# A change to a kernel

A Trainium2 kernel in raw Bass. Each change is traced through the code before it is run; then its result is given, and at the end why.

## The inputs

From the reference program:

~~~python
kernel_name = 'mk_prb_d1_jaxref_r4_321df6'
_drawn_inputs = setup_inputs
def setup_inputs(seed: int=0):
    np.random.seed(seed)
    _w = jnp.asarray
    def _L0_attn_setup():
        import jax, jax.numpy as jnp
        import numpy as np
        NUM_HEADS = 16
        ROPE_BASE = 10000.0
        def _rotate_half(x):
            half = x.shape[-1] // 2
            x1, x2 = (x[..., :half], x[..., half:])
            return jnp.concatenate((-x2, x1), axis=-1)
        def _rope_cos_sin(seq_len, dim, dtype):
            inv_freq = 1.0 / ROPE_BASE ** (jnp.arange(0, dim, 2, dtype=jnp.float32) / dim)
            t = jnp.arange(seq_len, dtype=jnp.float32)
            freqs = jnp.einsum('i,j->ij', t, inv_freq)
            emb = jnp.concatenate((freqs, freqs), axis=-1)
            return (emb.astype(dtype), None)
        key = jax.random.key(seed)
        k1, k2, k3 = jax.random.split(key, 3)
        B, S, D = (4, 256, 512)
        return {'hidden_states': jax.random.normal(k1, (B, S, D), dtype=jnp.float32), 'w_qkv': jax.random.normal(k2, (3 * D, D), dtype=jnp.float32) * 0.02, 'b_qkv': jax.random.normal(k3, (3 * D,), dtype=jnp.float32) * 0.02}
    _L0_attn_in = _L0_attn_setup()
    def _L0_ffn_setup():
        import jax, jax.numpy as jnp
        import numpy as np
        GROUP_SIZE = 64
        def ternary_quant(w_fp32, g=GROUP_SIZE):
            w = w_fp32.astype(jnp.bfloat16)
            w_g = w.reshape(-1, g)
            scale = jnp.clip(jnp.mean(jnp.abs(w_g), axis=-1, keepdims=True), 1e-08, None)
            q = jnp.clip(jnp.round(w_g / scale), -1, 1)
            w_hat = (q * scale).reshape(w.shape)
            return w + jax.lax.stop_gradient(w_hat - w)
        def rms_norm(x):
            eps = jnp.finfo(x.dtype).eps.astype(jnp.float32)
            xf = x.astype(jnp.float32)
            inv = jax.lax.rsqrt(jnp.mean(xf * xf, axis=-1, keepdims=True) + eps)
            return (xf * inv).astype(x.dtype)
        key = jax.random.key(seed)
        k1, k2, k3 = jax.random.split(key, 3)
        B, S, D = (2, 512, 512)
        H = 4 * D
        x = jax.random.normal(k1, (B, S, D), dtype=jnp.float32).astype(jnp.bfloat16)
        w_gate_up = jax.random.normal(k2, (2 * H, D), dtype=jnp.float32) * 0.02
        w_proj = jax.random.normal(k3, (D, H), dtype=jnp.float32) * 0.02
        return {'x': x, 'w_gate_up': w_gate_up, 'w_proj': w_proj}
    _L0_ffn_in = _L0_ffn_setup()
    _d = {'L0_attn_hidden_states': _L0_attn_in['hidden_states'], 'L0_attn_w_qkv': _L0_attn_in['w_qkv'], 'L0_attn_b_qkv': _L0_attn_in['b_qkv'], 'L0_ffn_w_gate_up': _L0_ffn_in['w_gate_up'], 'L0_ffn_w_proj': _L0_ffn_in['w_proj']}
    _x0 = _d['L0_attn_hidden_states']
    _d['L0_attn_hidden_states'] = jax.random.normal(jax.random.fold_in(jax.random.key(seed), 1), (1, 4096, 512), dtype=_x0.dtype)
    del _x0
    return _d
def setup_inputs(seed=0):
    import zlib
    import numpy as np
    out = dict(_drawn_inputs(seed))
    spreads = {}
    factors = {'L0_attn_w_qkv': 2.983, 'L0_attn_b_qkv': 3.284}
    for name, (base, spread) in spreads.items():
        noise = np.random.default_rng([zlib.crc32(name.encode()), seed]).standard_normal(out[name].shape)
        drawn = base * np.exp(spread * noise) if base else spread * noise
        out[name] = jnp.asarray(drawn.astype(out[name].dtype))
    for name, factor in factors.items():
        out[name] = (out[name] * factor).astype(out[name].dtype)
    return out
~~~

## The kernel

This version passes the check below. Parts that the changes do not touch are left out, as marked.

~~~python
import itertools
from contextlib import ExitStack
import numpy as np
import concourse.bass as bass
from concourse import mybir
ALU = mybir.AluOpType
ACT = mybir.ActivationFunctionType
AX = mybir.AxisListType
F32 = mybir.dt.float32
F32R = mybir.dt.float32r
BF16 = mybir.dt.bfloat16
P = 128
T = 4096
D = 512
HEADS = 16
HD = D // HEADS
HID = 4 * D
G = 512
NG = T // G
TPG = G // P
NT = T // P
KT = D // P
HT = HID // P
QKT = 2 * D // P
QUANT = 2 * HID * KT * P // P + HT * D
QC = QUANT // G
QPG = QC // NG
QGROUP = 64
GU_COLS = 2 * HT * KT * P
DMA = 16
MASKED = -1.0e30
SCALE = 1.0 / float(np.sqrt(np.float32(HD)))
LN_EPS = 1e-5
RMS_EPS = float(np.finfo(np.float32).eps)
ROT = [(i + HD // 2) % HD for i in range(HD)]
def declare(nc):
    dram = lambda name, shape, dt: nc.dram_tensor(name, shape, dt, kind="Internal").ap()
    return dict(
        xn=dram("xn_split", [NG, 2, P, KT, G], F32),
        wt=dram("w_ternary", [NG, P, QPG * G], F32),
        qk=dram("qk_split", [2, 2, HEADS // 8, 2, P, T], F32),
        v=dram("v_tokens", [NT, P, D], F32),
        y=dram("y_heads", [HEADS, P, NT, HD], F32),
    )
class Own:
    def __init__(self, eng, sem, start=0):
        self.eng, self.sem, self.start, self.n = eng, sem, start, 0
    def step(self, ins):
        self.later(ins)
        self.wait()
    def later(self, ins):
        self.n += 1
        ins.then_inc(self.sem, 1)
    def wait(self):
        self.eng.wait_ge(self.sem, self.start + self.n)
def constants(nc, ctx, K):
    sb = lambda name, shape, dt: ctx.enter_context(nc.sbuf_tensor(name, shape, dt))
    K["ident"] = sb("ident", [P, P], F32)
    K["identr"] = sb("identr", [P, P], F32R)
    K["mask_k"] = sb("mask_k", [P, P], F32R)
# ... lines 61 to 66 stand in the diff
    with dblock:
        draft = lambda name: dblock.enter_context(nc.sbuf_tensor(name, [P, P], F32))
        lower = draft("lower")
        block = dblock.enter_context(nc.Block())
        @block.gpsimd
        def _(pool):
            own = Own(pool, K["const_step"])
            own.step(pool.memset(K["ident"][:, :], 0.0))
            own.step(pool.memset(lower[:, :], 0.0))
            own.step(pool.memset(K["fold"][:, :], 0.0))
            own.step(pool.memset(K["block1"][:, :], 0.0))
# ... lines 78 to 83 stand in the diff
                                        fill=MASKED, base=0, pattern=[[1, P]], channel_multiplier=-1))
            for to, frm in ((K["identr"], K["ident"]), (K["mask_k"], lower)):
                own.step(pool.tensor_copy(to[:, :], frm[:, :]))
            for a in range(P // HD):
                own.step(pool.affine_select(out=K["fold"][:, :], in_=K["fold"][:, :],
                                            compare_op=ALU.not_equal, fill=1.0, base=-HD * a,
                                            pattern=[[-1, HD]], channel_multiplier=1))
def project(nc, K, S, x, w_qkv, b_qk, b_v, rope, w_mlp):
    cols = QPG * G
    SLOTS = TPG + QKT
    CHUNKS = NG * QPG
    PJ = 4
    EB = 4
    WB = 4
    HALVES = 2
    KPH = QPG // HALVES
    BROWS = 33
    BIAS = 16 * DMA
    LAST = NG * SLOTS + 5
    STATS, MEAN, ROOT, APPLY, TURN, HIGH, LOW = 10, 9, 7, 5, 3, 2, 2
    assert KT * 3 * D == 2 * cols
    chunk_at = {15 * n // 8: n for n in range(CHUNKS)}
    def started(u):
        return None if u < 0 else chunk_at.get(u)
    def tile_of(u):
        return (u // SLOTS, u % SLOTS) if 0 <= u < NG * SLOTS else (None, None)
    def rows_of(u):
        g, s = tile_of(u)
        return (g, s - TPG) if g is not None and s >= TPG else (None, None)
    def next_group(u, lead):
        g, s = divmod(u + lead, SLOTS)
        return g if s == 0 and 0 < g < NG else None
    ctx = ExitStack()
    with ctx:
        sb = lambda name, shape, dt: ctx.enter_context(nc.sbuf_tensor(name, shape, dt))
        ps = lambda name, shape, dt: ctx.enter_context(nc.psum_tensor(name, shape, dt))
        sem = lambda name: ctx.enter_context(nc.semaphore(name))
        w_hi = sb("w_hi", [P, KT, 3 * D], F32R)
        w_lo = sb("w_lo", [P, KT, 3 * D], F32R)
        xg = [sb(f"xg{b}", [P, TPG, D], F32) for b in range(2)]
        stats = sb("stats", [P, TPG, 6], F32)
        mv = sb("mv", [P, TPG, 2], F32)
        ve = sb("ve", [P, TPG], F32)
        sd = sb("sd", [P, TPG], F32)
        r1 = sb("r1", [P, TPG], F32)
        r2 = sb("r2", [P, TPG], F32)
        r3 = sb("r3", [P, TPG], F32)
        r4 = sb("r4", [P, TPG], F32)
# ... lines 132 to 179 left out
        dve_step = sem("dve_step")
# ... lines 181 to 184 left out
        def halves(k, ab):
            pairs = drawn(k).rearrange("p (y f d) -> p y f d", f=4, d=HD // 2)
            return pairs[:, :, 1:3, :] if ab else pairs[:, :, 0:4:3, :]
        def kept(w, k, ab):
            return w[:, k, ab * D:(ab + 1) * D].rearrange("p (y f d) -> p y f d", f=2, d=HD // 2)
# ... lines 190 to 194 left out
        def _(sp):
# ... lines 196 to 220 left out
            sp.dma_start(bv[:, :], b_v.broadcast_to([BROWS, D])).then_inc(bv_loaded, DMA)
# ... lines 222 to 232 left out
            for u in range(LAST + 5):
# ... lines 234 to 252 left out
                if n is not None and n % KPH == KPH - 1:
                    i = n // KPH
                    sp.wait_ge(wqo_ready, n + 1)
                    half = slice(i % HALVES * KPH * G, (i % HALVES + 1) * KPH * G)
                    sp.dma_start(S["wt"][i // HALVES][:, half], wqo[:, half].bitcast(F32)).then_inc(wqo_stored[i % HALVES], DMA)
# ... lines 258 to 266 left out
        def _(dve):
            own = Own(dve, dve_step)
            def norm_stats(g):
                b = g % 2
                dve.wait_ge(x_loaded[b], DMA * (g // 2 + 1))
                for t in range(TPG):
                    last = dve.bn_stats(stats[:, t, :], xg[b][:, t, :])
                own.later(last)
            def norm_mean(g):
                own.wait()
                dve.sem_inc(gate, 1)
                for t in range(TPG):
                    last = dve.bn_aggr(mv[:, t, :], stats[:, t, :])
                own.step(last)
                if g >= 1:
                    dve.wait_ge(sd_ready, g)
                dve.tensor_scalar(ve[:, :], mv[:, :, 1], LN_EPS, None, ALU.add).then_inc(var_ready, 1)
            def norm_root(g, step):
                if step == 0:
                    dve.wait_ge(sd_ready, g + 1)
                    dve.wait_ge(var_ready, g + 1)
                    own.later(dve.reciprocal(r1[:, :], sd[:, :]))
                    return
                own.wait()
                if step == 1:
                    own.later(dve.tensor_tensor(r2[:, :], r1[:, :], ve[:, :], ALU.mult))
                elif step == 2:
                    own.later(dve.scalar_tensor_tensor(out=r3[:, :], in0=r2[:, :], scalar=1.0, in1=sd[:, :],
                                                       op0=ALU.mult, op1=ALU.add))
                elif step == 3:
                    own.later(dve.tensor_scalar(r4[:, :], r3[:, :], 0.5, None, ALU.mult))
                elif step == 4:
                    if g >= 1:
                        dve.wait_ge(xn_ready, 2 * g)
                    own.later(dve.reciprocal(rstd[:, :], r4[:, :]))
                else:
                    dve.scalar_tensor_tensor(out=nmr[:, :], in0=mv[:, :, 0], scalar=-1.0, in1=rstd[:, :],
                                             op0=ALU.mult, op1=ALU.mult).then_inc(rstd_ready, 1)
# ... lines 305 to 309 left out
            def straight(g, e):
# ... lines 311 to 317 left out
                own.later(dve.scalar_tensor_tensor(out=er[e % EB][:, :], in0=pj[(TPG + e) % PJ][:, :],
                                                   scalar=bqk[:, e:e + 1], in1=cs[g % 2][:, 0, :],
                                                   op0=ALU.add, op1=ALU.mult))
            def crossed(g, e):
# ... lines 322 to 324 left out
                dve.scalar_tensor_tensor(out=cross[e % 2][:, :], in0=pj[(TPG + e) % PJ][:, :],
                                         scalar=bqk[:, e:e + 1], in1=cs[g % 2][:, 1, :],
                                         op0=ALU.add, op1=ALU.mult).then_inc(e_read, 1)
            def turned(g, e):
                own.wait()
                dve.wait_ge(e_read, QKT * g + (e | 1) + 1)
                dve.tensor_tensor(er[e % EB][:, :], er[e % EB][:, :], cross[1 - e % 2][:, :],
                                  ALU.subtract if e % 2 else ALU.add).then_inc(er_ready, 1)
# ... lines 333 to 340 left out
            def ternary(n, step):
                j = n % WB
                if step == 0:
                    dve.wait_ge(wm_ready, n + 1)
                    own.later(dve.tensor_scalar(wc[:, :], wm[n % 2][:, :], 1e-8, None, ALU.max))
                    return
                own.wait()
                if step == 1:
                    own.later(dve.scalar_tensor_tensor(out=wk[:, :], in0=wc[:, :], scalar=257.0 / 512.0,
                                                       in1=wa[j][:, :], op0=ALU.mult, op1=ALU.is_lt))
                elif step == 2:
                    own.later(dve.tensor_tensor(wks[:, :], wk[:, :], wc[:, :], ALU.mult))
                elif step == 3:
                    own.later(dve.tensor_tensor(wh[:, :], wks[:, :], wg[j][:, :], ALU.mult))
                elif step == 4:
                    own.later(dve.tensor_tensor(wks[:, :], wh[:, :], wb[j][:, :], ALU.subtract))
                else:
                    if n >= WB:
                        dve.wait_ge(wqo_ready, n - WB + 1)
                    dve.tensor_tensor(wo[j][:, :], wb[j][:, :], wks[:, :], ALU.add).then_inc(wo_ready, 1)
# ... lines 361 to 369 left out
            dve.tensor_tensor(bvr[HD:BROWS, :], bv[HD:BROWS, :], bvh[HD:BROWS, :].bitcast(F32),
# ... lines 371 to 373 left out
            for k in range(KT):
                dve.wait_ge(w_hi_ready, k + 2)
                for ab in range(2):
                    last = dve.tensor_tensor(kept(w_lo, k, ab), halves(k, ab), kept(w_hi, k, ab).bitcast(F32),
                                             ALU.subtract)
                last.then_inc(w_split, 1)
            dve.wait_ge(bias_loaded, BIAS)
            for u in range(LAST + 4):
# ... lines 382 to 415 left out
                if gr is not None and e % 2:
                    turned(gr, e - 1)
# ... lines 418 to 425 left out
                if gr is not None and e % 2:
                    turned(gr, e)
# ... lines 428 to 435 left out
        def _(act):
# ... lines 437 to 441 left out
            def norm_apply(g, half):
                b = g % 2
                act.wait_ge(rstd_ready, g + 1)
                for t in (2 * half, 2 * half + 1):
                    last = act.activation(xg[b][:, t, :], xg[b][:, t, :], ACT.Identity, bias=nmr[:, t:t + 1],
                                          scale=rstd[:, t:t + 1])
                last.then_inc(xn_ready, 1)
# ... lines 449 to 485 left out
            for half in range(2):
                norm_apply(0, half)
# ... lines 488 to 493 left out
            for k in range(KT):
                act.wait_ge(wqk_loaded[k], DMA)
                for ab in range(2):
                    last = act.activation(kept(w_hi, k, ab), halves(k, ab), ACT.Copy)
                last.then_inc(w_hi_ready, 1)
# ... lines 499 to 532 left out
        def _(pe):
# ... lines 534 to 539 left out
            def transposes(g, t):
# ... lines 541 to 544 left out
                for k in range(KT):
                    last = pe.transpose(tr[t % 2][:, k, :], xg[g % 2][:, t, k * P:(k + 1) * P], K["ident"][:, :])
                last.then_inc(tr_ready, 1)
            def v_tile(g, t):
# ... lines 549 to 555 left out
                for k in range(KT):
# ... lines 557 to 559 left out
                    last = pe.matmul(out, x_lo[b][:, k, tok], w_hi[:, k, wv], start=False, stop=(k == KT - 1))
                last.then_inc(v_ready, 1)
            def rows(g, e):
# ... lines 563 to 565 left out
                for k in range(KT):
                    pe.matmul(out, half_rows(w_hi, k, e), x_hi[b][:, k, :], start=(k == 0), stop=False)
                    pe.matmul(out, half_rows(w_hi, k, e), x_lo[b][:, k, :], start=False, stop=False)
                    last = pe.matmul(out, half_rows(w_lo, k, e), x_hi[b][:, k, :], start=False, stop=(k == KT - 1))
                last.then_inc(e_ready, 1)
# ... lines 571 to 596 left out
def shared(nc, K):
    ctx = K["scope"] = ExitStack()
    K["cols"] = ctx.enter_context(nc.sbuf_tensor("cols", [P, GU_COLS], F32R))
    K["qk_loaded"] = [ctx.enter_context(nc.semaphore(f"qk_loaded{b}")) for b in range(2)]
    K["kst"] = [K["cols"][:, b * T:(b + 1) * T] for b in range(2)]
    K["qst"] = [K["cols"][:, (2 + b) * T:(3 + b) * T] for b in range(2)]
def load_half_rows(sp, K, S, h, i):
    b, ab, part = h % 2, i // 6, i % 3
    block = slice(HD // 2 * (h % 8), HD // 2 * (h % 8 + 1))
# ... lines 606 to 611 left out
    to = slice(rows * HD + HD // 2 * ab, rows * HD + HD // 2 * (ab + 1))
    sp.dma_start(dst[to, :].bitcast(F32), S["qk"][qk, hl, h // 8, ab, block, :]).then_inc(K["qk_loaded"][b], DMA)
def mlp(nc, K, S, x):
    shared(nc, K)
    ctx = ExitStack()
    with ctx:
        sb = lambda name, shape, dt: ctx.enter_context(nc.sbuf_tensor(name, shape, dt))
        ps = lambda name, shape, dt: ctx.enter_context(nc.psum_tensor(name, shape, dt))
        sem = lambda name: ctx.enter_context(nc.semaphore(name))
# ... lines 621 to 653 left out
        dve_step = sem("m_dve_step")
# ... lines 655 to 660 left out
        def _(sp):
# ... lines 662 to 674 left out
            def store_y(g):
                for t in range(TPG):
                    sp.wait_ge(y_ready, TPG * g + t + 3)
                    sp.dma_start(S["y"][:, :, TPG * g + t, :].rearrange("h p d -> p h d"),
                                 yt[t % 2][:, :].rearrange("p (h d) -> p h d", d=HD)).then_inc(y_stored[t % 2], DMA)
# ... lines 680 to 696 left out
        def _(pe):
            pe.sem_inc(ss_ready, 1)
            def group(g, first):
                for j in range(HT):
                    for u in range(2):
# ... lines 702 to 706 left out
                        elif first and (at == KT * P or at % cols < KT * P):
# ... lines 708 to 711 left out
                        for k in range(KT):
                            w = gu_wt[:, at + k * P:at + (k + 1) * P]
                            pe.matmul(out, w, x_hi[:, k, :], start=(k == 0), stop=False)
                            last = pe.matmul(out, w, x_lo[:, k, :], start=False, stop=(k == KT - 1))
                        last.then_inc(gu_ready, 1)
                for t in range(TPG):
                    tok = slice(t * P, (t + 1) * P)
                    pe.wait_ge(y_ready, TPG * g + t + 1)
                    for j in range(HT):
# ... lines 721 to 727 left out
                        last = pe.matmul(pr[t % 2][:, :], h_lo[:, j, tok], w, start=False, stop=(j == HT - 1))
                    last.then_inc(pr_ready, 1)
                    if t == 0:
                        pe.wait_ge(sqa_step, HT * (g + 1) + 2)
                        for s in range(TPG):
                            last = pe.matmul(pss[:, s:s + 1], sqa[:, s * P:(s + 1) * P], K["ones_hd"][:, 0:1],
                                             start=True, stop=True)
                        last.then_inc(ss_ready, 1)
# ... lines 736 to 756 left out
        def _(pool):
            pool.sem_inc(sqa_step, 2)
            with pool.Fori(0, NG) as g:
                for j in range(HT):
# ... lines 761 to 765 left out
                    else:
                        pool.wait_ge(sqa_step, HT * g + j + 2)
                        pool.tensor_tensor(sqa[:, :], sqa[:, :], sq[j % 2][:, :], ALU.add).then_inc(sqa_step, 1)
        DVE_STEPS = 5
        @block.vector
        def _(dve):
# ... lines 772 to 774 left out
            with dve.Fori(0, NG) as g:
                own = Own(dve, dve_step, DVE_STEPS * g)
                for j in range(HT + 1):
                    if j < HT:
# ... lines 779 to 782 left out
                        dve.tensor_tensor(hf[j % 2][:, :], sg[j % 2][:, :], gu[2 * (j % 2) + 1][:, :],
                                          ALU.mult).then_inc(hf_ready, 1)
# ... lines 785 to 789 left out
                dve.tensor_scalar(ms[:, :], pss[:, :], 1.0 / HID, RMS_EPS, ALU.mult, ALU.add).then_inc(ms_ready, 1)
                dve.wait_ge(msd_ready, g + 1)
                own.step(dve.reciprocal(r1[:, :], sd[:, :]))
                own.step(dve.tensor_tensor(r2[:, :], r1[:, :], ms[:, :], ALU.mult))
                own.step(dve.scalar_tensor_tensor(out=r3[:, :], in0=r2[:, :], scalar=1.0, in1=sd[:, :],
                                                  op0=ALU.mult, op1=ALU.add))
                own.step(dve.tensor_scalar(r1[:, :], r3[:, :], 0.5, None, ALU.mult))
                own.step(dve.reciprocal(inv[:, :], r1[:, :]))
                dve.wait_ge(xr_loaded, DMA * (g + 1))
                for t in range(TPG):
                    dve.wait_ge(pr_ready, TPG * g + t + 1)
                    dve.wait_ge(y_stored[t % 2], (TPG // 2 * g + t // 2 + 1) * DMA)
                    dve.scalar_tensor_tensor(out=yt[t % 2][:, :], in0=pr[t % 2][:, :], scalar=inv[:, t:t + 1],
                                             in1=xr[:, t, :], op0=ALU.mult, op1=ALU.add).then_inc(y_ready, 1)
def attend(nc, K, S, out):
# ... lines 805 to 812 left out
    RING = 10
    GROUPS = 4
    BANKS = 3
    FOLD_LAG = 3
    ROWS = 3 * HD
    MROWS = 2
# ... lines 819 to 829 left out
    def pooled(n):
        _, _, g, q = quads[n]
        return q < (g - 1 if g in SUMMED else g)
    values_by = [0]
    adds_by = [0]
    for n in range(RUN):
        values_by.append(values_by[-1] + (not diagonal(n)))
        adds_by.append(adds_by[-1] + pooled(n))
# ... lines 838 to 841 left out
    def freed(n):
        kk = NG * quads[n][0] + quads[n][1]
        return 0 if pooled(n) else kk + 1
# ... lines 845 to 847 left out
    for n in range(RUN):
        for p in coming(n):
            if p in ends:
                ended[n] = ends[p]
    ahead_groups = sum(at < AHEAD for at in ends)
    fold_after, turn_in = {}, {}
    for n in range(RUN - 1):
        if diagonal(n):
            at = max([n + FOLD_LAG] + [f + 2 for f in fold_after])
            if at + 2 < RUN:
                fold_after[at], turn_in[at + 1] = n, n
    tail = [n for n in range(RUN) if diagonal(n) and n not in fold_after.values()]
    def together(n):
        _, _, g, q = quads[n]
        if q == g or (q % 2 == 0 and q < g - 1):
            return []
        return [n - 1, n] if q % 2 else [n]
    def group(n):
        return NG * quads[n][0] + quads[n][1]
    def free(n):
        return n not in fold_after and n not in turn_in and n - 1 not in turn_in
    rows_at, limit = {}, RUN
    for n in sorted(ended, reverse=True):
        kk = ended[n]
        at = next(at for lead in ROW_LEADS for at in range(min(limit - 1, begins[kk] - lead), n + 2, -1) if free(at))
        rows_at[at], limit = kk, at
    ctx = ExitStack()
    with K["scope"], ctx:
        sb = lambda name, shape, dt: ctx.enter_context(nc.sbuf_tensor(name, shape, dt))
        ps = lambda name, shape, dt: ctx.enter_context(nc.psum_tensor(name, shape, dt))
        sem = lambda name: ctx.enter_context(nc.semaphore(name))
        kst, qst, qk_loaded = K["kst"], K["qst"], K["qk_loaded"]
        vh = [sb(f"vh{b}", [P, NT, HD], F32) for b in range(2)]
        yh = [sb(f"yh{b}", [P, NT, HD], F32) for b in range(2)]
        pt = [sb(f"p{b}", [P, TPG, G], F32) for b in range(RING)]
        pmax = [sb(f"pmax{b}", [P, TPG, NG], F32) for b in range(2)]
        gmax = [sb(f"gmax{b}", [P, TPG], F32) for b in range(GROUPS)]
        nm = [sb(f"nm{b}", [P, MROWS, TPG], F32R) for b in range(GROUPS)]
        acc = [sb(f"acc{b}", [P, 2, G], F32) for b in range(GROUPS)]
        ot = [sb(f"ot{b}", [P, G], F32) for b in range(GROUPS)]
        lines = [sb(f"lines{b}", [MROWS * TPG, P], F32R) for b in range(GROUPS)]
        folds = sb("folds", [P, 2 * P], F32)
        rec = sb("rec", [P, TPG], F32)
        masked = [sb(f"masked{t}", [P, G], F32) for t in range(TPG)]
        mask_q = sb("mask_q", [P, G], F32)
        st = [ps(f"st{b}", [P, G], F32) for b in range(BANKS)]
        mx = [ps(f"mx{b}", [P, G], F32) for b in range(BANKS)]
# ... lines 895 to 901 stand in the diff
        out_stored = [sem(f"out_stored{b}") for b in range(2)]
        mx_ready, mx_read = sem("mx_ready"), sem("mx_read")
        gmax_ready = sem("gmax_ready")
        nm_ready, nmt_ready, line_ready = sem("nm_ready"), sem("nmt_ready"), sem("line_ready")
        row_loaded = [sem(f"row_loaded{b}") for b in range(GROUPS)]
        st_ready, p_ready = sem("st_ready"), sem("p_ready")
        pv_done = sem("pv_done")
        sum_done = sem("sum_done")
        o_copied = sem("o_copied")
        fold_done = sem("fold_done")
        fold_read = sem("fold_read")
# ... lines 913 to 919 stand in the diff
            return slice(j * P if diagonal(n) else 0, G)
        @block.sync
        def _(sp):
            out_v = out.rearrange("(t p) (h d) -> h p t d", p=P, d=HD)
            def load_values(h, i):
                t = slice(i * VT, (i + 1) * VT)
                sp.dma_start(vh[h % 2][:, t, :], S["v"][t, :, h * HD:(h + 1) * HD].rearrange("n p d -> p n d")).then_inc(v_loaded[h % 2], DMA)
            def load_y(h):
                sp.dma_start(yh[h % 2][:, :, :], S["y"][h]).then_inc(y_loaded[h % 2], DMA)
            def store_out(h, i):
                t = slice(i * VT, (i + 1) * VT)
                sp.dma_start(out_v[h][:, t, :], yh[h % 2][:, t, :]).then_inc(out_stored[h % 2], DMA)
            def spread(kk):
                b, h, g = kk % GROUPS, kk // NG, ORDER[kk % NG]
                sp.wait_ge(line_ready, kk + 1)
                sp.dma_start(qst[h % 2][ROWS:ROWS + MROWS, g * G:(g + 1) * G].bitcast(F32),
                             lines[b][:, :].bitcast(F32)).then_inc(row_loaded[b], DMA)
            for i in range(PIECES):
                load_values(0, i)
            load_y(0)
            for kk in range(ahead_groups):
                spread(kk)
            for n in range(RUN):
                h, at = n // QUADS, n % QUADS
                if n in rows_at:
                    spread(rows_at[n])
                if LOAD_AT <= at < LOAD_AT + 12 and h + 1 < HEADS:
                    sp.wait_ge(p_ready, TPG * n)
                    if at == LOAD_AT and h >= 1:
                        sp.wait_ge(fold_done, NG * h)
                    load_half_rows(sp, K, S, h + 1, at - LOAD_AT)
                i = at - LOAD_AT - 12
                if 0 <= i < PIECES and h + 1 < HEADS:
                    sp.wait_ge(p_ready, TPG * n)
                    load_values(h + 1, i)
                i = at - LOAD_AT - 12 - PIECES
                if 0 <= i < PIECES and h >= 1:
                    sp.wait_ge(p_ready, TPG * n)
                    sp.wait_ge(out_ready, h)
                    store_out(h - 1, i)
                if at == QUADS - 1 and h + 1 < HEADS:
                    if h >= 1:
                        sp.wait_ge(out_stored[(h - 1) % 2], PIECES * DMA * ((h - 1) // 2 + 1))
                    load_y(h + 1)
            sp.wait_ge(out_ready, HEADS)
            for i in range(PIECES):
                store_out(HEADS - 1, i)
# ... lines 967 to 969 left out
        def _(pe):
# ... lines 971 to 981 left out
            def turn_maxima(kk):
                pe.wait_ge(nm_ready, kk + 1)
                pe.transpose(misc[0:MROWS * TPG, 0:P], nm[kk % GROUPS][:, :, :].rearrange("p r t -> p (r t)").bitcast(F32),
                             K["ident"][:, :]).then_inc(nmt_ready, 1)
            def scores(n, j):
                h, _, g, q = quads[n]
                m, b = TPG * n + j, h % 2
                if j == 0 and q == 0:
                    kk = group(n)
                    pe.wait_ge(row_loaded[kk % GROUPS], DMA * (kk // GROUPS + 1))
                if m >= BANKS:
                    pe.wait_ge(p_ready, m - BANKS + 1)
                kb, w, bank = TPG * q + j, width(n, j), st[m % BANKS]
                last = pe.matmul(bank[:, w], kst[b][0:ROWS + MROWS, kb * P:(kb + 1) * P],
                                 qst[b][0:ROWS + MROWS, g * G + w.start:(g + 1) * G], start=True, stop=q < g)
                if q == g:
                    last = pe.matmul(bank[:, w.start:w.start + P], K["identr"][:, :], K["mask_k"][:, :],
                                     start=False, stop=True)
                last.then_inc(st_ready, 1)
            def values(n):
                h, k, g, q = quads[n]
                pe.wait_ge(p_ready, TPG * (n + 1))
                if q == 0 and k == 0:
                    pe.wait_ge(v_loaded[h % 2], PIECES * DMA * (1 + h // 2))
                if q == 0 and copied_by[group(n)] > 0:
                    pe.wait_ge(o_copied, copied_by[group(n)])
                for j in range(TPG):
                    last = pe.matmul(pv[j * HD:(j + 1) * HD, :], vh[h % 2][:, TPG * q + j, :], pt[n % RING][:, j, :],
                                     start=(q == 0), stop=(q == g - 1), skip_group_check=True)
                last.then_inc(pv_done, 1)
            def fold_group(n):
                h, _, g, _ = quads[n]
                kk, p = group(n), pt[n % RING]
                pe.wait_ge(p_ready, TPG * (n + 1))
                if g > 0:
                    pe.wait_ge(o_copied, copied_by[kk + 1])
                    for t in range(TPG):
                        pe.matmul(num[t * HD:(t + 1) * HD, :], K["fold"][:, :], ot[kk % GROUPS][:, t * P:(t + 1) * P],
                                  start=True, stop=False, skip_group_check=True)
                for s in range(TPG + 1):
                    for c in range(TPG):
                        tile = slice(c * HD, (c + 1) * HD)
                        if s <= c:
                            j, t = s, c
                            last = pe.matmul(num[tile, :], vh[h % 2][:, TPG * g + j, :], p[:, j, t * P:(t + 1) * P],
                                             start=(g == 0 and j == 0), stop=(j == t), skip_group_check=True)
                        else:
                            j, t = s - c - 1, TPG - 1 - c
                            last = pe.matmul(den[tile, :], K["ones_hd"][:, :], p[:, j, t * P:(t + 1) * P],
                                             start=(j == 0), stop=(g == 0 and j == t), skip_group_check=True)
                if g in SUMMED:
                    for j in range(TPG):
                        for c in range(TPG):
                            t = TPG - 1 - c
                            pe.matmul(den[c * HD:(c + 1) * HD, :], K["ones_hd"][:, :],
                                      pt[(n - 1) % RING][:, j, t * P:(t + 1) * P], start=False, stop=False,
# ... lines 1038 to 1055 stand in the diff
                if p in ends:
                    waiting.append((p + BANKS + 1, ends[p]))
                if waiting and (p == waiting[0][0] or p == AHEAD - 1):
                    kk = waiting.pop(0)[1]
                    if kk >= 1:
                        pe.wait_ge(line_ready, kk)
                    turn_maxima(kk)
            assert not waiting
            pe.wait_ge(ones_set, 2)
            for j in range(TPG):
                scores(0, j)
            rows_free, folds_free = ahead_groups, 0
            for n in range(RUN):
                ahead = coming(n)
                for j in range(TPG):
                    if n + 1 < RUN:
                        scores(n + 1, j)
                    if j < len(ahead):
                        max_chunk(ahead[j])
                if n in rows_at:
                    pe.wait_ge(line_ready, rows_free)
                    if folds_free > 0:
                        pe.wait_ge(fold_read, folds_free)
                    turn_maxima(rows_at[n])
                    rows_free = rows_at[n] + 1
                if n in turn_in:
                    turn_group(turn_in[n])
                for m in together(n):
                    values(m)
                if n in fold_after:
                    pe.wait_ge(line_ready, rows_free)
                    if folds_free > 0:
                        pe.wait_ge(fold_read, folds_free)
                    fold_group(fold_after[n])
                    folds_free = group(fold_after[n]) + 1
            for n in tail:
                pe.wait_ge(fold_read, folds_free)
                fold_group(n)
                turn_group(n)
                folds_free = group(n) + 1
        @block.scalar
        def _(act):
            def lines_of(kk):
                b = kk % GROUPS
                act.wait_ge(nmt_ready, kk + 1)
                if kk >= GROUPS:
                    act.wait_ge(row_loaded[b], DMA * (kk // GROUPS))
                act.activation(lines[b][:, :], misc[0:MROWS * TPG, 0:P], ACT.Copy).then_inc(line_ready, 1)
            def exps(n, blocks):
                old = n - RING
                for j in blocks:
                    act.wait_ge(st_ready, TPG * n + j + 1)
                    if j == 0 and old >= 0:
                        if freed(old) > 0:
                            act.wait_ge(fold_done, freed(old))
                        else:
                            act.wait_ge(pv_done, values_by[old + 1])
                            act.wait_ge(sum_done, adds_by[old + 1])
                    w = width(n, j)
                    act.activation(pt[n % RING][:, j, w], st[(TPG * n + j) % BANKS][:, w], ACT.Exp,
                                   scale=SCALE).then_inc(p_ready, 1)
            def copy_products(n):
                kk = group(n)
                act.wait_ge(pv_done, values_by[n + 1])
                if kk >= GROUPS:
                    act.wait_ge(fold_done, kk - GROUPS + 1)
                act.activation(ot[kk % GROUPS][:, :], pv[:, :], ACT.Copy).then_inc(o_copied, 1)
            def unload_fold(n):
                kk = group(n)
                act.wait_ge(fold_done, kk + 1)
                if kk >= 1:
                    act.wait_ge(turn_done, kk)
                act.activation(folds[:, :], misc[:, 0:2 * P], ACT.Copy).then_inc(folded_ready, 1)
            for kk in range(ahead_groups):
                lines_of(kk)
            exps(0, range(TPG))
            for n in range(RUN):
                if n + 1 < RUN:
                    exps(n + 1, range(0, 2))
                if n in turn_in:
                    unload_fold(turn_in[n])
                if n >= 1 and diagonal(n) and quads[n][2] > 0:
                    copy_products(n - 1)
                if n + 1 < RUN:
                    exps(n + 1, range(2, TPG))
                if n in rows_at:
                    lines_of(rows_at[n])
            for n in tail:
# ... lines 1144 to 1150 stand in the diff
                dve.wait_ge(mx_ready, p + 1)
                if kc < g:
                    dve.reduce_max(pmax[k % 2][:, t, kc:kc + 1], mx[p % BANKS][:, :], axis=AX.X).then_inc(mx_read, 1)
                else:
                    if p >= 2:
                        dve.wait_ge(mx_read, p - 1)
                    dve.tensor_tensor_reduce(masked[t][:, 0:w], mx[p % BANKS][:, 0:w], mask_q[:, G - w:G],
                                             1.0, MASKED, ALU.add, ALU.max, pmax[k % 2][:, t, kc:kc + 1]).then_inc(mx_read, 1)
            def group_max(p):
                kk = ends[p]
                g = ORDER[kk % NG]
                dve.wait_ge(mx_read, p + 1)
                if kk >= GROUPS:
                    dve.wait_ge(nm_ready, kk - GROUPS + 1)
                dve.tensor_reduce(gmax[kk % GROUPS][:, :], pmax[kk % 2][:, :, 0:g + 1], axis=AX.X, op=ALU.max,
                                  negate=True).then_inc(gmax_ready, 1)
# ... lines 1167 to 1187 stand in the diff
            dve.wait_ge(mask_set, 2)
            for p in range(AHEAD):
                max_chunk(p)
                if p - 1 in ends:
                    group_max(p - 1)
            for n in range(RUN):
                ahead = coming(n)
                for j in range(TPG):
                    if j < len(ahead):
                        max_chunk(ahead[j])
                        if ahead[j] - 1 in ends:
                            group_max(ahead[j] - 1)
                    if j < 3 and n - 1 in turn_in:
                        add_output(turn_in[n - 1], j)
                if not ahead and len(chunks) - 1 in coming(n - 1):
                    group_max(len(chunks) - 1)
            for n in tail:
                for step in range(3):
                    add_output(n, step)
        @block.gpsimd
        def _(pool):
            pool.memset(mask_q[:, :], 0.0).then_inc(mask_set, 1)
            pool.wait_ge(mask_set, 1)
            pool.affine_select(out=mask_q[:, G - P:], in_=mask_q[:, G - P:], compare_op=ALU.is_ge, fill=MASKED, base=0,
                               pattern=[[-1, P]], channel_multiplier=1).then_inc(mask_set, 1)
            pool.wait_ge(mask_set, 2)
            for b in range(2):
                pool.memset(kst[b][ROWS:ROWS + MROWS, :].bitcast(F32), 1.0).then_inc(ones_set, 1)
            pool.wait_ge(ones_set, 2)
            own = Own(pool, pool_step)
            def add(out, a, b):
                own.step(pool.tensor_tensor(out, a, b, ALU.add))
            def negate(kk):
                parts, m = nm[kk % GROUPS], gmax[kk % GROUPS]
                pool.wait_ge(gmax_ready, kk + 1)
                if kk >= GROUPS:
                    pool.wait_ge(nmt_ready, kk - GROUPS + 1)
                pool.sem_inc(pool_gate, 1)
                own.step(pool.tensor_copy(parts[:, 0, :], m[:, :]))
                pool.tensor_tensor(parts[:, 1, :], m[:, :], parts[:, 0, :].bitcast(F32),
                                   ALU.subtract).then_inc(nm_ready, 1)
            for kk in range(ahead_groups):
                negate(kk)
            for n in range(RUN):
                if n - 1 in ended:
                    negate(ended[n - 1])
                if not pooled(n):
                    continue
                _, _, g, q = quads[n]
                kk = group(n)
                e, a = pt[n % RING], acc[kk % GROUPS]
                if q == 0:
                    pool.wait_ge(p_ready, TPG * n + 4)
                    if kk >= GROUPS:
                        pool.wait_ge(fold_done, kk - GROUPS + 1)
                    add(a[:, :, :], e[:, 0:2, :], e[:, 2:4, :])
                else:
                    pool.wait_ge(p_ready, TPG * n + 2)
# ... lines 1246 to 1251 stand in the diff
    ang = np.arange(T, dtype=np.float32)[:, None] * inv[None, :]
    ang = np.concatenate([ang, ang], axis=1).astype(np.float32)
    sign = np.where(np.arange(HD) < HD // 2, -1.0, 1.0).astype(np.float32)
    both = np.stack([np.cos(ang), np.sin(ang) * sign], axis=0)
    rows = np.tile(both, (1, 1, P // HD))
    return np.ascontiguousarray(rows.reshape(2, NG, G, P).transpose(1, 3, 0, 2)).astype(np.float32)
def build(nc, x, w_qkv, b_qk, b_v, w_mlp, rope, out):
    S = declare(nc)
    K = {}
    xv = x.rearrange("(g t p) d -> g p t d", t=TPG, p=P)
    ctx = ExitStack()
    with ctx:
        constants(nc, ctx, K)
        project(nc, K, S, xv, w_qkv, b_qk, b_v, rope, w_mlp)
        mlp(nc, K, S, xv)
        attend(nc, K, S, out)
def kernel(L0_attn_hidden_states, L0_attn_w_qkv, L0_attn_b_qkv, L0_ffn_w_gate_up, L0_ffn_w_proj):
    import concourse.bacc as _bacc
    from concourse.bass_utils import run_bass_kernel_spmd as _run
    x = np.ascontiguousarray(np.asarray(L0_attn_hidden_states).reshape(T, D))
    w = np.asarray(L0_attn_w_qkv).reshape(HEADS, 3, HD, KT, P).transpose(4, 3, 1, 0, 2)
    w_qkv = np.ascontiguousarray(w.reshape(P, KT * 3 * D))
    b = np.asarray(L0_attn_b_qkv).reshape(HEADS, 3, HD).transpose(1, 0, 2)
    b_qk = np.ascontiguousarray(b[:2].reshape(QKT, P).T)
    b_v = np.ascontiguousarray(b[2].reshape(1, D))
    gu = np.asarray(L0_ffn_w_gate_up).reshape(2, HT, P, KT, P).transpose(4, 1, 0, 3, 2).reshape(P, GU_COLS)
    pr = np.asarray(L0_ffn_w_proj).reshape(D, HT, P).transpose(2, 1, 0).reshape(P, HT * D)
    w_mlp = np.concatenate([gu, pr], axis=1).reshape(P, NG, QPG * G).transpose(1, 0, 2)
    arrays = {"x": x, "w_qkv": w_qkv, "b_qk": b_qk, "b_v": b_v, "w_mlp": np.ascontiguousarray(w_mlp), "rope": _rope_tables()}
    nc = _bacc.Bacc("TRN2", target_bir_lowering=False, num_devices=1)
    args = [nc.dram_tensor(n, a.shape, mybir.dt.from_np(a.dtype), kind="ExternalInput").ap() for n, a in arrays.items()]
    out = nc.dram_tensor("out", (T, D), F32, kind="ExternalOutput").ap()
    build(nc, *args, out)
    r = _run(nc, [arrays], core_ids=[0])
    return r.results[0]["out"].reshape(1, T, D)
~~~

## The check

Each version is built for the chip and then run in the instruction-level simulator with its race detector on. The run must end, and the outputs must be finite and agree with the reference within bounds. A version can fail by a data race, a semaphore race, a deadlock, NaN or inf, wrong values, a read of memory that it has not written, or a refusal by the build. The simulator fills memory that was never written with NaN and refuses most reads of bytes that still belong to an earlier tile.

## Change 1, to the kernel above

~~~diff
--- before.py
+++ after.py
@@ -61,6 +61,7 @@
     K["block1"] = sb("block1", [P, P], BF16)
     K["fold"] = sb("fold", [P, HD], F32)
     K["ones_hd"] = sb("ones_hd", [P, HD], F32)
+    K["pick"] = sb("pick", [P, TPG], F32)
     K["const_step"] = ctx.enter_context(nc.semaphore("const_step"))
     K["const_ready"] = ctx.enter_context(nc.semaphore("const_ready"))
     dblock = ExitStack()
@@ -78,6 +79,9 @@
             own.step(pool.memset(K["block1"][0:QGROUP, 0:QGROUP], 1.0))
             own.step(pool.memset(K["block1"][QGROUP:P, QGROUP:P], 1.0))
             own.step(pool.memset(K["ones_hd"][:, :], 1.0))
+            own.step(pool.memset(K["pick"][:, :], 0.0))
+            own.step(pool.affine_select(out=K["pick"][:, :], in_=K["pick"][:, :], compare_op=ALU.not_equal,
+                                        fill=1.0, base=-HD * (TPG - 1), pattern=[[HD, TPG]], channel_multiplier=1))
             own.step(pool.affine_select(out=K["ident"][:, :], in_=K["ident"][:, :], compare_op=ALU.not_equal,
                                         fill=1.0, base=0, pattern=[[-1, P]], channel_multiplier=1))
             own.step(pool.affine_select(out=lower[:, :], in_=lower[:, :], compare_op=ALU.is_ge,
@@ -895,7 +899,7 @@
         pv = ps("pv", [P, G], F32)
         misc = ps("misc", [P, G], F32)
         num, den = misc[:, 0:P], misc[:, P:2 * P]
-        turned = misc[:, 2 * P:].rearrange("p (k n) -> p k n", k=2)
+        products, totals = misc[:, 2 * P:3 * P], misc[:, 3 * P:3 * P + TPG]
         ones_set, mask_set = sem("ones_set"), sem("mask_set")
         v_loaded = [sem(f"v_loaded{b}") for b in range(2)]
         y_loaded = [sem(f"y_loaded{b}") for b in range(2)]
@@ -913,7 +917,8 @@
         folded_ready = sem("folded_ready")
         turn_done = sem("turn_done")
         out_ready = sem("out_ready")
-        dve_step, pool_step = sem("a_dve_step"), sem("a_pool_step")
+        rec_ready, ratio_ready = sem("rec_ready"), sem("ratio_ready")
+        pool_step = sem("a_pool_step")
         pool_gate = sem("pool_gate")
         block = ctx.enter_context(nc.Block())
         def width(n, j):
@@ -1038,18 +1043,16 @@
                                       skip_group_check=True)
                 if g > 0:
                     pe.wait_ge(sum_done, adds_by[n])
-                    for half in range(2):
-                        for c in range(TPG):
-                            t = TPG - 1 - c
-                            last = pe.matmul(den[c * HD:(c + 1) * HD, :], K["ones_hd"][:, :],
-                                             acc[kk % GROUPS][:, half, t * P:(t + 1) * P], start=False,
-                                             stop=(half == 1), skip_group_check=True)
+                    for c in range(TPG):
+                        t = TPG - 1 - c
+                        last = pe.matmul(den[c * HD:(c + 1) * HD, :], K["ones_hd"][:, :],
+                                         acc[kk % GROUPS][:, 0, t * P:(t + 1) * P], start=False, stop=True,
+                                         skip_group_check=True)
                 last.then_inc(fold_done, 1)
             def turn_group(n):
                 pe.wait_ge(folded_ready, group(n) + 1)
-                for k in range(2):
-                    last = pe.transpose(turned[:, k, :], folds[:, k * P:(k + 1) * P], K["ident"][:, :])
-                last.then_inc(turn_done, 1)
+                pe.transpose(products, folds[:, 0:P], K["ident"][:, :])
+                pe.matmul(totals, folds[:, P:2 * P], K["pick"][:, :], start=True, stop=True).then_inc(turn_done, 1)
             waiting = []
             for p in range(AHEAD):
                 max_chunk(p)
@@ -1144,7 +1147,6 @@
                 unload_fold(n)
         @block.vector
         def _(dve):
-            own = Own(dve, dve_step)
             def max_chunk(p):
                 _, k, g, t, kc = chunks[p]
                 w = (t + 1) * P if kc == g else G
@@ -1167,25 +1169,23 @@
             def add_output(n, step):
                 h, k, g, _ = quads[n]
                 kk = group(n)
-                products, totals = (turned[:, s, :].rearrange("p (t d) -> p t d", d=HD) for s in range(2))
+                per_head = lambda ap: ap.rearrange("p (t d) -> p t d", d=HD)
+                y = yh[h % 2][:, TPG * g:TPG * (g + 1), :]
                 if step == 0:
                     dve.wait_ge(turn_done, kk + 1)
-                    own.later(dve.reciprocal(rec[:, :], totals[:, :, 0]))
-                    return
-                if step == 1:
-                    own.wait()
+                    dve.reciprocal(rec[:, :], totals).then_inc(rec_ready, 1)
+                elif step == 1:
+                    dve.wait_ge(rec_ready, kk + 1)
+                    dve.tensor_tensor(per_head(products), per_head(products), rec[:, :].unsqueeze(2).broadcast_to([P, TPG, HD]),
+                                      ALU.mult).then_inc(ratio_ready, 1)
+                else:
                     if k == 0:
                         dve.wait_ge(y_loaded[h % 2], DMA * (h // 2 + 1))
-                for t in (2 * step - 2, 2 * step - 1):
-                    y = yh[h % 2][:, TPG * g + t, :]
-                    last = dve.scalar_tensor_tensor(out=y, in0=products[:, t, :], scalar=rec[:, TPG - 1 - t:TPG - t],
-                                                    in1=y, op0=ALU.mult, op1=ALU.add)
-                if step == 2:
-                    last.then_inc(fold_read, 1)
+                    dve.wait_ge(ratio_ready, kk + 1)
+                    dve.tensor_tensor(y, per_head(products), y, ALU.add).then_inc(fold_read, 1)
                     if k == NG - 1:
                         dve.wait_ge(fold_read, kk + 1)
                         dve.sem_inc(out_ready, 1)
-            dve.wait_ge(mask_set, 2)
             for p in range(AHEAD):
                 max_chunk(p)
                 if p - 1 in ends:
@@ -1246,6 +1246,8 @@
                     add(a[:, :, :], a[:, :, :], e[:, 0:2, :])
                     pool.wait_ge(p_ready, TPG * n + 4)
                     add(a[:, :, :], a[:, :, :], e[:, 2:4, :])
+                if not pooled(n + 1):
+                    add(a[:, 0, :], a[:, 0, :], a[:, 1, :])
                 pool.sem_inc(sum_done, 1)
 def _rope_tables():
     inv = (np.float32(1.0) / np.power(np.float32(10000.0), np.arange(0, HD, 2, dtype=np.float32) / np.float32(HD))).astype(np.float32)
~~~

### Trace

1. The diff, hunk by hunk.
 - `constants`: new SBUF `K["pick"]`, [128, 4] F32, 16 bytes per partition.
 - Pool constants: memset of `pick` and an `affine_select` with base -96, pattern step 32, channel multiplier 1.
 - `misc`: `turned` becomes `products` (columns 256..383) and `totals` (384..387).
 - Semaphores: `dve_step` is dropped, `rec_ready` and `ratio_ready` are added.
 - `fold_group`: the accumulator part of `den` takes one half of `acc` instead of two.
 - `turn_group`: one transpose for products and one matmul with `pick` for totals.
 - `block.vector`: `own` is dropped, `add_output` is rewritten in three whole-tile steps, and `dve.wait_ge(mask_set, 2)` before the `AHEAD` loop is deleted.
 - Pool: an extra add folds `a[:, 1, :]` into `a[:, 0, :]` when `not pooled(n + 1)`.

2. `pick`. The fill lands where -96 + p + 32·i = 0: i=0 gives p=96, i=1 p=64, i=2 p=32, i=3 p=0. Both instructions go through `own.step`, so the memset is complete before the select reads it. `den` tile c holds block t = 3 - c, so block t sits at partitions 96 - 32t, all 32 carrying the same sum since `ones_hd` is all ones. The Trainium skill's TensorE page gives a matmul as `lhsT.T @ rhs`, so `totals[tok, t]` = den[96 - 32t, tok]. The index agrees with block t, and the shapes are [128,128] by [128,4] into [128,4].

3. Does the new matmul destroy `products`? It is a `start=True` group in the bank of `misc`. The PSUM page states that `first_mm` clears written bits over the bank and leaves data alone. The transpose result is finished and nothing accumulates on it afterwards; both instructions are TensorE, whose matmuls complete in program order. The `turn_done` increment sits on the last one. `num` and `den` have already been copied to `folds`, which `folded_ready` shows. Closed.

4. The pool sum. For a group with g=3 not in `SUMMED`, pooled quads are q=0,1,2. At q=0 and q=1 `pooled(n + 1)` is true and no extra add runs; at q=2, n+1 is the diagonal q=3, so half 1 is folded into half 0 once. For a summed group the last pooled q is g-2 and n+1 has q=g-1, not pooled. The largest n in `range(RUN)` ends in a diagonal, which is skipped by `continue`, so n+1 remains a valid quad. The add goes through `own.step`, which waits for completion before `pool.sem_inc(sum_done, 1)`. The count per quad is unchanged, so `adds_by` still matches, and PE's `wait_ge(sum_done, adds_by[n])` covers the folded half.

5. `add_output`, kk=0. Step 0 waits `turn_done` 1, writes `rec`, and increments `rec_ready` to 1. Step 1 waits `rec_ready` 1, multiplies `products` in place in PSUM in F32, and increments `ratio_ready` to 1. Step 2 waits for that and adds to `y`, raising `fold_read` to 1. Each tensor-tensor has one PSUM tensor and one SBUF tensor, which the PSUM page permits. Block t pairs with `rec[:, t]`, consistent with step 2 above. The former early return is replaced by `elif`; the call loops issue steps 0, 1, 2, so the counts reach kk+1.

6. Can the next group overwrite `rec` or `products` too soon? For kk=1, step 0 waits `turn_done` 2. PE issues that after `fold_group`, which waits `fold_read` at `folds_free` = 1, and that increment comes from step 2, after the `ratio_ready` wait. So reads of kk=0 precede. `turn_maxima`, which writes the same bank, also waits `fold_read`. The in-place PSUM write therefore meets no concurrent TensorE write in the bank on these lines.

7. The deleted `dve.wait_ge(mask_set, 2)`. The question is whether something else orders `mask_q` before DVE's first read. Writers: `pool.memset(mask_q[:, :], 0.0).then_inc(mask_set, 1)` and the `affine_select` on its last 128 columns, also incrementing `mask_set`. Reader: `dve.tensor_tensor_reduce(masked[t][:, 0:w], mx[...], mask_q[:, G - w:G], ...)` in `max_chunk` when `kc == g`. The vector block is printed whole between the diff and the listing, and no other wait on `mask_set` appears in it.

8. Candidates for an indirect order. `max_chunk(p)` waits `mx_ready` p+1 from TensorE, and `mx_read` p-1 from DVE itself. TensorE's own `pe.wait_ge(ones_set, 2)`, which would imply the mask since Pool waits `mask_set` 2 before the `kst` memsets, stands after its `AHEAD` loop. Inside that loop, `turn_maxima` waits `nm_ready`, which Pool raises only after the mask, but it is first called at p = end + `BANKS` + 1 or at `AHEAD` - 1, and that `nm_ready` itself depends on `group_max` over the already computed diagonal maxima. `group_max` waits `nm_ready` only for kk >= 4. So the first group's diagonal chunks have no path back to Pool's `affine_select`. TensorE's `max_chunk` body is among the left-out lines; nothing printed makes it wait on Pool, and its scores need no mask.

9. Trace of the first group. Pool starts with a 512-column memset, waits, then selects 128 columns. Meanwhile PE does chunk 0 and onward, and DVE reaches the first chunk with `kc == g`, for t=0 reading `mask_q[:, 384:512]`, precisely the columns `affine_select` rewrites. `mask_q` belongs to this block. The removed line was the only cross-engine order printed. The Trainium skill says engines run in parallel and meet only through semaphores. So an unordered write and read of the same SBUF bytes remain, whatever the timing.

10. Remaining places: dropped `own` has no leftover use in the vector block, and `dve_step` is not named elsewhere in `attend`. Space grows by 16 bytes. No cycle appears in the new waits.

11. Weighing. The arithmetic and new semaphores hold. The missing wait leaves Pool's writes of `mask_q` unordered with DVE's first diagonal reads. If DVE ran early enough it could also read unfilled bytes, but the unordered pair exists on every schedule, so the forecast is a data race, with a hidden wait in PE's `max_chunk` the only doubt.

Verdict before the run: it fails with a data race (chance of passing: 7 in 100).

### Result

The version failed with a data race.

~~~text
RaceCondition: Single-core race (core 0)
READ(mask_q) without proper synchronization with prior op WRITE(mask_q) which is Pool instruction #161, but this READ is only synchronized with Pool instructions through #160.
Prior Instruction I-39006 :  PL Memset out=[dt.float32@mask_q_set:[[512, 128], [1, 512]]] mode=Const constant=0  update:S[mask_set]++1
Current Instruction I-32704 : DVE TENSOR_TENSOR_REDUCE_ADD_MAX wait:S[mx_read]>=6 out=[dt.float32@masked0_set:[[512, 128], [1, 128]], dt.float32@pmax0_set+7:[[32, 128], [1, 1]]] in=[dt.float32@mx1_set:[[512, 128], [1, 128]], dt.float32@mask_q_set+384:[[512, 128], [1, 128]], -1000000000000000000000000000000, 1] isa_opcode=174 verify=True op_name=TENSOR_TENSOR_REDUCE_ADD_MAX rd1_en=True subdim=0 shape=CustomDveShape.TTSS imm2=0.0 row=1 perf_max=0 stateful=False 
~~~

## Trying a fix

Step 9 found this fault. Pool's `Memset` of `mask_q`, instruction #161, is unordered with the DVE reduce on `mx1`, which waits only `mx_read` >= 6 and reads `mask_q` from 384. DVE needs both `mask_set` increments before its first diagonal chunk, so the deleted wait must return.

~~~diff
--- before.py
+++ after.py
@@ -1187,4 +1187,5 @@
                         dve.wait_ge(fold_read, kk + 1)
                         dve.sem_inc(out_ready, 1)
+            dve.wait_ge(mask_set, 2)
             for p in range(AHEAD):
                 max_chunk(p)
~~~

The wait stands before every `max_chunk` on DVE and counts both the memset and the `affine_select`, so all reads of `mask_q` follow them. Pool reaches 2 without needing DVE, so no cycle arises. The risk is a second fault hidden so far, in the in-place products, the `pick` matmul or the folded `acc` half; the printed waits and indices of those agree. Chance of passing: 90 in 100.

The patched version passed the check.

The run confirms that the restored wait cures the race; the patched version was not run on a chip. `pick`, the in-place products and the folded `acc` half passed with it, but were not tested alone. "waits only `mx_read` >= 6" is false of the reader: `dve.wait_ge(mx_ready, p + 1)` also stands before it. The patch gives up overlap of the mask fill with the first chunks where `kc < g`, and nothing else of the change. "the deleted wait must return" is stricter than the rule: the same wait just before DVE's first chunk with `kc == g` would also order these reads, though that was not run.

## Why change 1 failed

The deciding rule comes from the message and from the Trainium skill's overview: engines run in parallel and meet only through semaphores. Before the change, the wait on `mask_set` for both of Pool's increments, placed ahead of DVE's first chunk, protected these reads. By that page, unsynchronised access to one memory is a real hazard, so a chip could read an unfinished mask. How often Pool would lose the race there is not run.

The trace in hindsight. Steps 7 to 9 decided it. Step 8 rested on left-out lines, TensorE's `max_chunk` body; the result settles that doubt, since no order reached DVE through it. Step 10's claim about `dve_step` also rests partly on lines of `attend` left out. The patched version, one line different, passed, which supports the closings of steps 2 to 6 in the simulator only.

To carry over. When a rewrite of one helper deletes a wait placed beside it, list which buffers that semaphore guards and find every access that relied on the wait, on that engine or on one ordered through it, then look for another path from the guarded access to the first of them.
